# A change to a kernel

A Trainium2 kernel in Tile for eight cores. Each change is traced through the code before it is run; then its result is given, and at the end why.

## The reference

~~~python
import numpy as np
import jax
import jax.numpy as jnp
def _softmax(x, axis=-1):
    return jax.nn.softmax(x, axis=axis)
def _gelu(x):
    return jax.nn.gelu(x, approximate=True)
def _silu(x):
    return jax.nn.silu(x)
def _sigmoid(x):
    return jax.nn.sigmoid(x)
def _layernorm(x, axis=-1, eps=1e-05):
    m = jnp.mean(x, axis=axis, keepdims=True)
    v = jnp.var(x, axis=axis, keepdims=True)
    return (x - m) / jnp.sqrt(v + eps)
def _scatter_add(tgt, idx, src, axis=0):
    return tgt.at[idx].add(src)
def _segment_sum(src, seg, n):
    return jax.ops.segment_sum(src, seg, n)
kernel_name = 'mk_prb_d1_jaxref_r8_2f543c'
def setup_float32(seed: int=0):
    np.random.seed(seed)
    _w = jnp.asarray
    def _L0_attn_setup():
        import jax, jax.numpy as jnp
        import numpy as np
        B, S, HID = (2, 256, 256)
        NH, NKV, HD = (32, 4, 128)
        EPS = 1e-06
        ROPE_THETA = 1000000.0
        def _rms_norm(x, w):
            xf = x.astype(jnp.float32)
            var = jnp.mean(xf * xf, axis=-1, keepdims=True)
            return (w * (xf * jax.lax.rsqrt(var + EPS))).astype(x.dtype)
        def _rope_tables(seq_len, head_dim, dtype):
            inv_freq = 1.0 / ROPE_THETA ** (jnp.arange(0, head_dim, 2, dtype=jnp.float32) / head_dim)
            t = jnp.arange(seq_len, dtype=jnp.float32)
            freqs = jnp.outer(t, inv_freq)
            emb = jnp.concatenate([freqs, freqs], axis=-1)
            return (jnp.cos(emb).astype(dtype), jnp.sin(emb).astype(dtype))
        def _rotate_half(x):
            x1, x2 = jnp.split(x, 2, axis=-1)
            return jnp.concatenate([-x2, x1], axis=-1)
        def _apply_rope(q, k, cos, sin):
            cos = cos[None, None, :, :]
            sin = sin[None, None, :, :]
            q = q * cos + _rotate_half(q) * sin
            k = k * cos + _rotate_half(k) * sin
            return (q, k)
        key = jax.random.key(0)
        ks = jax.random.split(key, 7)
        s = 0.02
        return {'hidden_states': jax.random.normal(ks[0], (B, S, HID), jnp.float32), 'Wq': jax.random.normal(ks[1], (HID, NH * HD), jnp.float32) * s, 'Wk': jax.random.normal(ks[2], (HID, NKV * HD), jnp.float32) * s, 'Wv': jax.random.normal(ks[3], (HID, NKV * HD), jnp.float32) * s, 'Wo': jax.random.normal(ks[4], (NH * HD, HID), jnp.float32) * s, 'q_norm_w': jnp.ones((HD,), jnp.float32), 'k_norm_w': jnp.ones((HD,), jnp.float32)}
    _L0_attn_in = _L0_attn_setup()
    def _L0_ffn_setup():
        import jax, jax.numpy as jnp
        import numpy as np
        BF16 = jnp.bfloat16
        E4M3 = jnp.float8_e4m3fn
        FEATURES = 256
        HIDDEN = 1024
        B, S = (4, 256)
        def _qdot(x, w, out_dtype=BF16):
            return jnp.dot(x.astype(E4M3), w.astype(E4M3), preferred_element_type=out_dtype)
        key = jax.random.key(0)
        k1, k2, k3 = jax.random.split(key, 3)
        x = jax.random.normal(k1, (B, S, FEATURES), dtype=BF16)
        w_gating = jax.random.normal(k2, (2, FEATURES, HIDDEN), dtype=jnp.float32) / np.sqrt(FEATURES)
        w_linear = jax.random.normal(k3, (HIDDEN, FEATURES), dtype=jnp.float32) / np.sqrt(HIDDEN)
        return {'x': x, 'w_gating': w_gating, 'w_linear': w_linear}
    _L0_ffn_in = _L0_ffn_setup()
    _d = {'L0_attn_hidden_states': _L0_attn_in['hidden_states'], 'L0_attn_Wq': _L0_attn_in['Wq'], 'L0_attn_Wk': _L0_attn_in['Wk'], 'L0_attn_Wv': _L0_attn_in['Wv'], 'L0_attn_Wo': _L0_attn_in['Wo'], 'L0_attn_q_norm_w': _L0_attn_in['q_norm_w'], 'L0_attn_k_norm_w': _L0_attn_in['k_norm_w'], 'L0_ffn_w_gating': _L0_ffn_in['w_gating'], 'L0_ffn_w_linear': _L0_ffn_in['w_linear']}
    _x0 = _d['L0_attn_hidden_states']
    _d['L0_attn_hidden_states'] = jax.random.normal(jax.random.fold_in(jax.random.key(0), 1), (4, 512, 256), dtype=_x0.dtype)
    del _x0
    return _d
def reference_float32(L0_attn_hidden_states, L0_attn_Wq, L0_attn_Wk, L0_attn_Wv, L0_attn_Wo, L0_attn_q_norm_w, L0_attn_k_norm_w, L0_ffn_w_gating, L0_ffn_w_linear):
    def _L0_attn_ref(hidden_states, Wq, Wk, Wv, Wo, q_norm_w, k_norm_w):
        import jax, jax.numpy as jnp
        import numpy as np
        B, S, HID = (2, 256, 256)
        NH, NKV, HD = (32, 4, 128)
        EPS = 1e-06
        ROPE_THETA = 1000000.0
        def _rms_norm(x, w):
            xf = x.astype(jnp.float32)
            var = jnp.mean(xf * xf, axis=-1, keepdims=True)
            return (w * (xf * jax.lax.rsqrt(var + EPS))).astype(x.dtype)
        def _rope_tables(seq_len, head_dim, dtype):
            inv_freq = 1.0 / ROPE_THETA ** (jnp.arange(0, head_dim, 2, dtype=jnp.float32) / head_dim)
            t = jnp.arange(seq_len, dtype=jnp.float32)
            freqs = jnp.outer(t, inv_freq)
            emb = jnp.concatenate([freqs, freqs], axis=-1)
            return (jnp.cos(emb).astype(dtype), jnp.sin(emb).astype(dtype))
        def _rotate_half(x):
            x1, x2 = jnp.split(x, 2, axis=-1)
            return jnp.concatenate([-x2, x1], axis=-1)
        def _apply_rope(q, k, cos, sin):
            cos = cos[None, None, :, :]
            sin = sin[None, None, :, :]
            q = q * cos + _rotate_half(q) * sin
            k = k * cos + _rotate_half(k) * sin
            return (q, k)
        b, s, _ = hidden_states.shape
        scaling = HD ** (-0.5)
        q = (hidden_states @ Wq).reshape(b, s, NH, HD)
        k = (hidden_states @ Wk).reshape(b, s, NKV, HD)
        v = (hidden_states @ Wv).reshape(b, s, NKV, HD)
        q = _rms_norm(q, q_norm_w)
        k = _rms_norm(k, k_norm_w)
        q = jnp.transpose(q, (0, 2, 1, 3))
        k = jnp.transpose(k, (0, 2, 1, 3))
        v = jnp.transpose(v, (0, 2, 1, 3))
        cos, sin = _rope_tables(s, HD, q.dtype)
        q, k = _apply_rope(q, k, cos, sin)
        groups = NH // NKV
        k = jnp.repeat(k, groups, axis=1)
        v = jnp.repeat(v, groups, axis=1)
        scores = jnp.einsum('bhqd,bhkd->bhqk', q, k) * scaling
        causal = jnp.tril(jnp.ones((s, s), bool))
        scores = jnp.where(causal[None, None], scores, jnp.finfo(scores.dtype).min)
        attn = jax.nn.softmax(scores.astype(jnp.float32), axis=-1).astype(q.dtype)
        out = jnp.einsum('bhqk,bhkd->bhqd', attn, v)
        out = jnp.transpose(out, (0, 2, 1, 3)).reshape(b, s, NH * HD)
        return out @ Wo
    def _L0_ffn_ref(x, w_gating, w_linear):
        import jax, jax.numpy as jnp
        import numpy as np
        BF16 = jnp.bfloat16
        E4M3 = jnp.float8_e4m3fn
        FEATURES = 256
        HIDDEN = 1024
        B, S = (4, 256)
        def _qdot(x, w, out_dtype=BF16):
            return jnp.dot(x.astype(E4M3), w.astype(E4M3), preferred_element_type=out_dtype)
        ff_gate = _qdot(x, w_gating[0])
        gate_value = jax.nn.gelu(ff_gate)
        ff1 = _qdot(x, w_gating[1])
        activations = gate_value * ff1
        outputs = _qdot(activations, w_linear)
        return outputs
    x = L0_attn_hidden_states
    xn = _layernorm(x, axis=-1)
    x = x + _L0_attn_ref(xn, L0_attn_Wq, L0_attn_Wk, L0_attn_Wv, L0_attn_Wo, L0_attn_q_norm_w, L0_attn_k_norm_w) + _L0_ffn_ref(xn, L0_ffn_w_gating, L0_ffn_w_linear)
    return x
_drawn_inputs = setup_float32
def setup_float32(seed=0):
    import zlib
    import numpy as np
    out = dict(_drawn_inputs(seed))
    spreads = {'L0_attn_q_norm_w': (1.0, 0.6), 'L0_attn_k_norm_w': (1.0, 0.6)}
    factors = {}
    for name, (base, spread) in spreads.items():
        noise = np.random.default_rng([zlib.crc32(name.encode()), seed]).standard_normal(out[name].shape)
        drawn = base * np.exp(spread * noise) if base else spread * noise
        out[name] = jnp.asarray(drawn.astype(out[name].dtype))
    for name, factor in factors.items():
        out[name] = (out[name] * factor).astype(out[name].dtype)
    return out
def setup_inputs():
    return {k: jnp.asarray(v).astype(jnp.bfloat16) for k, v in setup_float32(0).items()}
def reference(**inputs):
    out = reference_float32(**{k: v.astype(jnp.float32) for k, v in inputs.items()})
    return jax.tree.map(lambda v: v.astype(jnp.bfloat16), out)
~~~

## The kernel

This version passes the check below. Parts that the changes do not touch are left out, as marked.

~~~python
from contextlib import ExitStack
import ml_dtypes
import numpy as np
import concourse.tile as tile
from concourse import bass, mybir
from concourse.replica_groups import CoreAddress, get_dma_mask_from_physical, logical_to_physical_core_id
BF = mybir.dt.bfloat16
F32 = mybir.dt.float32
U16 = mybir.dt.uint16
I32 = mybir.dt.int32
ALU = mybir.AluOpType
ACTF = mybir.ActivationFunctionType
ET = mybir.EngineType
P = 128
NT = 4
# ... lines 16 to 32 left out
def _rope():
    inv = (1.0 / 1000000.0 ** (np.arange(0, 128, 2, dtype=np.float32) / 128)).astype(np.float32)
    f = np.outer(np.arange(512, dtype=np.float32), inv).astype(np.float32)
    e = np.concatenate([f, f], -1).T
# ... lines 37 to 45 left out
def kernel(tc: tile.TileContext, ins: dict, outs: list) -> None:
# ... lines 47 to 49 left out
    V, S, G, T, SP = nc.vector, nc.scalar, nc.gpsimd, nc.tensor, nc.sync
    with ExitStack() as ctx:
        cctx = ExitStack()
        cst = ctx.enter_context(tc.tile_pool(name="cst", bufs=1))
        wk = ctx.enter_context(tc.tile_pool(name="wk", bufs=2))
        psQ = ctx.enter_context(tc.tile_pool(name="psQ", bufs=2, space=bass.MemoryType.PSUM))
        psB = ctx.enter_context(tc.tile_pool(name="psB", bufs=1, space=bass.MemoryType.PSUM))
        psS = ctx.enter_context(tc.tile_pool(name="psS", bufs=2, space=bass.MemoryType.PSUM))
        psO = ctx.enter_context(tc.tile_pool(name="psO", bufs=1, space=bass.MemoryType.PSUM))
        psT = ctx.enter_context(tc.tile_pool(name="psT", bufs=1, space=bass.MemoryType.PSUM))
# ... lines 60 to 63 left out
        wv_sb = c([P, 2, 256], BF, "wv_sb")
        rp = c([P, 2, 512], BF, "rp")
        wrow = c([1, 2, 256], BF, "wrow")
        warm = c([P, 512], BF, "warm")
        one = c([1, 1], BF, "one")
# ... lines 69 to 75 left out
        wf = c([P, 4], F32, "wf")
        epsc = c([P, 2], F32, "epsc")
        tabs = [c([P, 2, 512], BF, "tab0"), c([P, 2, 512], BF, "tab1")]
# ... lines 79 to 82 left out
        xT = c([P, 2, 512], BF, "xT")
        xqT = c([P, 2, 512], BF, "xqT")
        kf = c([P, 2, 512], BF, "kf")
        rk = c([P, 2, 4], F32, "rk")
        v1 = c([P, NT, 2, 130], BF, "v1")
        wgq = c([P, 4, 512], BF, "wgq")
        wgm = c([P, 4, 512], BF, "wgm")
        wlq = c([P, 1024], BF, "wlq")
        wlm = c([P, 1024], BF, "wlm")
        gl = c([P, 4, 512], BF, "gl")
        ab = c([P, 4, 512], BF, "ab")
        am = c([P, 4, 512], BF, "am")
# ... lines 95 to 104 left out
        recs = c([P, 16, 4], F32, "recs")
        mines = {qt: c([P, 256], BF, f"mine{qt}") for qt in range(NT)}
        recvs = {qt: c([P, 8, 256], BF, f"recv{qt}") for qt in range(NT)}
# ... lines 108 to 111 left out
        for qt in range(NT - 1, -1, -1):
            for u4 in range(4):
                units.append(dict(kind="q", qt=qt, u4=u4, g=u4 // 2))
        NU = len(units)
        def get(i):
            return units[i] if 0 <= i < NU else None
        def pe_proj(u):
            ps = u["ps"] = psQ.tile([P, 512], F32, name="qps", tag="qps")
            if u["kind"] == "k":
                for k in range(2):
                    T.matmul(ps[:], wk_sb[:, k, u["g"] * P : (u["g"] + 1) * P], xT[:, k, :], start=(k == 0), stop=(k == 1))
            else:
                qt = u["qt"]
                for j in range(4):
                    h = u["u4"] * 4 + j
                    for k in range(2):
                        T.matmul(ps[:, j * P : (j + 1) * P], wq_sb[:, k, h * P : (h + 1) * P], xT[:, k, qt * P : (qt + 1) * P], start=(k == 0), stop=(k == 1))
        def act_evac(u):
            u["qb"] = wk.tile([P, 512], BF, name="qb", bufs=7)
            u["sq"] = wk.tile([P, 512], BF, name="sq", bufs=4)
            u["qs"] = wk.tile([P, 512], BF, name="qs", bufs=6)
            S.copy(out=u["qb"][:], in_=u["ps"][:])
            if not u.get("pool_sq"):
                S.activation(out=u["sq"][:], in_=u["ps"][:], func=ACTF.Square)
            else:
                G.tensor_tensor(out=u["sq"][:], in0=u["qb"][:], in1=u["qb"][:], op=ALU.mult)
            if u.get("pe_swap"):
                return
            SP.dma_start(out=u["qs"][0:64, :], in_=u["qb"][64:128, :])
            SP.dma_start(out=u["qs"][64:128, :], in_=u["qb"][0:64, :])
        def tile_qb(u):
            u["qb"] = wk.tile([P, 512], BF, name="qb", bufs=7)
            return u["qb"][:]
        def tile_sq(u):
            u["sq"] = wk.tile([P, 512], BF, name="sq", bufs=4)
            return u["sq"][:]
        def tab_of(u, i):
            if u["kind"] == "k":
                return v3(tabs[1][:, i, :])
            return tabs[0][:, i, u["qt"] * P : (u["qt"] + 1) * P].unsqueeze(1).to_broadcast([P, 4, P])
        def pe_swap(u):
            u["qs"] = psS.tile([P, 512], F32, name="qsp", tag="s")
            T.matmul(u["qs"][:], swp[:], u["qb"][:], start=True, stop=True)
        def pe_ssq(u, host=None):
            if host is None:
                pool, tag = (psB, "ss") if u["kind"] == "q" else (psT, "tp")
                host = pool.tile([P, 512], F32, name="ssx", tag=tag)[:]
            u["sc"] = host[:, 300:304]
            for j in range(4):
                T.matmul(u["sc"][:, j : j + 1], u["sq"][:, j * P : (j + 1) * P], inv128[:], start=True, stop=True)
        def act_rsqrt(u):
            ln = wk.tile([P, 4], F32, name="ln")
            S.activation(out=ln[:], in_=u["sc"], func=ACTF.Ln, bias=epsc[:, 0:1])
            if u["kind"] == "k":
                dst = rk[:, u["g"], :]
            else:
                u["rq"] = wk.tile([P, 4], BF, name="rq")
                dst = u["rq"][:]
            S.activation(out=dst, in_=ln[:], func=ACTF.Exp, scale=-0.5)
        def pe_bcast(u):
            u["ss"] = psB.tile([P, 512], F32, name="ss", tag="ss")
            for j in range(4):
                T.matmul(u["ss"][:, j * P : (j + 1) * P], u["rq"][:, j : j + 1].to_broadcast([P, P]), ident[:], start=True, stop=True)
        def dve_t(u, eng=None):
            u["t"] = wk.tile([P, 512], BF, name="rt", bufs=6)
            (eng or V).tensor_tensor(out=v3(u["t"][:]), in0=v3(u["qb"][:]), in1=tab_of(u, 0), op=ALU.mult)
        def pool_u(u, eng=None):
            u["u"] = wk.tile([P, 512], BF, name="ru", bufs=4)
            (eng or G).tensor_tensor(out=v3(u["u"][:]), in0=v3(u["qs"][:]), in1=tab_of(u, 1), op=ALU.mult)
        def dve_fin(u, mid=None):
            if u["kind"] == "k":
                V.tensor_tensor(out=kf[:, u["g"], :], in0=u["t"][:], in1=u["u"][:], op=ALU.add)
                return
            V.tensor_tensor(out=u["t"][:], in0=u["t"][:], in1=u["u"][:], op=ALU.add)
            if mid:
                mid()
            u["qf"] = qfs[:, u["qt"] * 4 + u["u4"], :]
            V.tensor_tensor(out=u["qf"], in0=u["t"][:], in1=u["ss"][:], op=ALU.mult)
        def pe_s(u, kt):
            s = psS.tile([P, 512], F32, name="s", tag="s")
            u.setdefault("s", {})[kt] = s
            ks = kfn if u.get("kn") else kf
            T.matmul(s[:], ks[:, u["g"], kt * P : (kt + 1) * P], u["qf"], start=True, stop=True)
        def act_exp(u, kt):
            pt = wk.tile([P, 512], BF, name=f"pt{kt}", tag=f"pt{kt}", bufs=3)
            u.setdefault("pt", {})[kt] = pt
            sc = {} if u.get("kn") else dict(scale=rk[:, u["g"], kt : kt + 1])
            S.activation(out=pt[:], in_=u["s"][kt][:], func=ACTF.Exp, **sc)
        def pool_mask(u):
# ... lines 201 to 223 stand in the diff
                T.transpose(u["tp"][:, j, :], u["on"][:, j * P : (j + 1) * P], ident[:])
        def dve_ot(u, act=False):
            (S.copy if act else V.tensor_copy)(out=oT[:, u["u4"] * 4 : u["u4"] * 4 + 4, u["qt"] * P : (u["qt"] + 1) * P], in_=u["tp"][:])
        def y_mm(y, qt, ffn_part, heads, start, stop):
            jobs = [(act[:, m, qt * P : (qt + 1) * P], wlq[:, m * 256 : (m + 1) * 256]) for m in range(4)] if ffn_part else []
            jobs += [(oT[:, h, qt * P : (qt + 1) * P], wo_sb[:, h, :]) for h in heads]
            for i, (l, r) in enumerate(jobs):
                T.matmul(y, l, r, start=start and i == 0, stop=stop and i == len(jobs) - 1)
        def y_evac(y, qt, first=True):
            if first:
                V.scalar_tensor_tensor(out=mines[qt][:], in0=x_sb[:, qt, :], scalar=0.5, in1=y, op0=ALU.mult, op1=ALU.add)
            else:
                V.tensor_tensor(out=mines[qt][:], in0=mines[qt][:], in1=y, op=ALU.add)
        def y_out(qt, ffn_part=True, heads=range(16), first=True):
            y = psQ.tile([P, 256], F32, name="y", tag="qps")
            y_mm(y[:], qt, ffn_part, heads, True, True)
            y_evac(y[:], qt, first)
        def e4m3_m(m, src):
            V.tensor_scalar(m.bitcast(U16), src.bitcast(U16), 0x7F80, None, ALU.bitwise_and)
            V.tensor_scalar(m, m, 2.0**-6, 24.0, ALU.max, ALU.mult)
# ... lines 244 to 246 left out
        bgq, pbgq = [], []
        def quant2(pairs, pool_sub):
            for dst, src, eb, m in pairs:
                bgq.append(lambda m=m, eb=eb: V.tensor_scalar(m.bitcast(U16), eb.bitcast(U16), 0x7F80, None, ALU.bitwise_and))
            for dst, src, eb, m in pairs:
                bgq.append(lambda m=m: V.tensor_scalar(m, m, 2.0**-6, 24.0, ALU.max, ALU.mult))
            for dst, src, eb, m in pairs:
                bgq.append(lambda dst=dst, src=src, m=m: V.tensor_tensor(out=dst, in0=src, in1=m, op=ALU.add))
                if pool_sub:
                    bgq[-1].then_pool = lambda dst=dst, m=m: G.tensor_tensor(out=dst, in0=dst, in1=m, op=ALU.subtract)
            for dst, src, eb, m in pairs:
                if not pool_sub:
                    bgq.append(lambda dst=dst, src=src, m=m: V.tensor_tensor(out=dst, in0=dst, in1=m, op=ALU.subtract))
        def pop(k=1):
            for _ in range(k):
                if bgq:
                    f = bgq.pop(0)
                    f()
                    if hasattr(f, "then_pool"):
                        pbgq.append(f.then_pool)
        def xq_tr():
            tp = psT.tile([P, NT, 2, P], BF, name="tpq", tag="tp")
            for t in range(NT):
                for k in range(2):
                    T.transpose(tp[:, t, k, :], xq[:, t, k * P : (k + 1) * P], ident[:])
# ... lines 272 to 292 stand in the diff
                if rank:
                    pnc, rid, mask = _to_rank0(arm, rank)
                    cc.remote_dma(recvs[qt][:, rank, :], mines[qt][:], remote_sem=cc.sems[qt], pid=pnc, routing_id=rid, dma_engine_mask=mask)
                else:
                    total = sum(_to_rank0(arm, r)[2].bit_count() for r in range(1, 8))
                    cc.wait_entry_barrier(synchronizes=[recvs[qt][:]])
                    cc.wait_inc(cc.sems[qt], total, acquire=[recvs[qt][:]])
        def check_dens():
            V.tensor_reduce(out=ok[:, 0:1], in_=recs[:].rearrange("p u j -> p (u j)"), op=ALU.max, axis=mybir.AxisListType.X)
            V.tensor_reduce(out=ok[:, 1:2], in_=recs[:].rearrange("p u j -> p (u j)"), op=ALU.min, axis=mybir.AxisListType.X)
            V.tensor_scalar(ok[:, 2:3], ok[:, 0:1], DEN_MAX, None, ALU.is_le)
            V.scalar_tensor_tensor(out=okb[:], in0=ok[:, 1:2], scalar=1.0 / DEN_MAX, in1=ok[:, 2:3], op0=ALU.is_ge, op1=ALU.mult)
            fp = psS.tile([P, 512], F32, name="fp", tag="s")
            T.matmul(fp[0:1, 0:1], okb[:], inv128[:], start=True, stop=True)
            V.tensor_scalar(flag[:], fp[0:1, 0:1].to_broadcast([1, 16]), -128.0, 128.0, ALU.mult, ALU.add)
            cc.remote_dma_broadcast_einops(flags[:], flag[:], remote_sem=cc.sems[NT], repeat="R p f -> S p R f")
        def final(qt, rc, own=True):
            rv = rc[qt][:].rearrange("p (b two) f -> p b two f", two=2)
            fin = wk.tile([P, 4, 256], BF, name="fin")
            if own:
                V.tensor_tensor(out=fin[:, 0, :], in0=mines[qt][:], in1=rc[qt][:, 1, :], op=ALU.add)
                V.tensor_tensor(out=fin[:, 1:4, :], in0=rv[:, 1:4, 0, :], in1=rv[:, 1:4, 1, :], op=ALU.add)
            else:
                V.tensor_tensor(out=fin[:], in0=rv[:, :, 0, :], in1=rv[:, :, 1, :], op=ALU.add)
            SP.dma_start(out=out[:, qt * P : (qt + 1) * P, :].rearrange("b p f -> p b f"), in_=fin[:])
        def k_norm(g):
            rkb = wk.tile([P, 4], BF, name="rkb")
            V.tensor_copy(out=rkb[:], in_=rk[:, g, :])
            bc = psT.tile([P, 512], F32, name="bc", tag="tp")
            for j in range(4):
                T.matmul(bc[:, j * P : (j + 1) * P], rkb[:, j : j + 1].to_broadcast([P, P]), ident[:], start=True, stop=True)
            V.tensor_tensor(out=kfn[:, g, :], in0=kf[:, g, :], in1=bc[:], op=ALU.mult)
        def fallback():
            qff = qfs[:].rearrange("p u n -> p (u n)")
            with tc.For_i(0, 8) as hh:
                for qt in range(NT):
                    for g in range(2):
                        nk = (qt + 1) * P
                        s = psS.tile([P, 512], F32, name="sfb", tag="s")
                        T.matmul(s[:, 0:nk], qff[:, bass.ds(hh * P + (qt * 2048 + g * 1024), P)], kfn[:, g, 0:nk], start=True, stop=True)
                        sf = wk.tile([P, 512], F32, name="sf")
                        V.tensor_copy(out=sf[:, 0:nk], in_=s[:, 0:nk])
                        G.affine_select(out=sf[:, nk - P : nk], in_=sf[:, nk - P : nk], compare_op=ALU.is_ge, fill=-3.0e38, base=0, pattern=[[-1, P]], channel_multiplier=1)
                        nm = wk.tile([P, 2], F32, name="nm")
                        V.tensor_reduce(out=nm[:, 0:1], in_=sf[:, 0:nk], op=ALU.max, axis=mybir.AxisListType.X)
                        V.tensor_scalar(nm[:, 1:2], nm[:, 0:1], -1.0, None, ALU.mult)
                        p = wk.tile([P, 512], BF, name="pfb")
                        S.activation(out=p[:, 0:nk], in_=sf[:, 0:nk], func=ACTF.Exp, bias=nm[:, 1:2])
                        tp = psT.tile([P, 4, P], BF, name="tfb", tag="tp")
                        for kt in range(qt + 1):
# ... lines 343 to 355 stand in the diff
            with tc.For_i(0, NT) as qi:
                y = psT.tile([P, 256], F32, name="yfb", tag="tp")
                for m in range(4):
                    T.matmul(y[:], act[:, m, bass.ds(qi * P, P)], wlq[:, m * 256 : (m + 1) * 256], start=(m == 0), stop=False)
                for h in range(16):
                    T.matmul(y[:], oT[:, h, bass.ds(qi * P, P)], wo_sb[:, h, :], start=False, stop=(h == 15))
                V.scalar_tensor_tensor(out=mine_all[:, bass.ds(qi, 1), :], in0=x_sb[:, bass.ds(qi, 1), :], scalar=0.5, in1=y[:].unsqueeze(1), op0=ALU.mult, op1=ALU.add)
            with tc.collective(replica_groups=GROUP, shared_outs=[recvs[q][:] for q in range(NT)], sems=NT) as cf:
                for qt in range(NT):
                    cf.remote_dma_broadcast_einops(recvs[qt][:], mine_all[:, qt, :], remote_sem=cf.sems[qt], repeat="R p f -> S p R f")
                for qt in range(NT):
                    cf.wait_inc(cf.sems[qt], 16, acquire=[recvs[qt][:]])
            for qt in range(NT):
                final(qt, recvs, own=False)
        with tc.manual_schedule(engines={ET.PE, ET.Activation, ET.DVE, ET.Pool, ET.SP}):
            xv = hid[0].rearrange("(t p) f -> p t f", p=P)
            wqv = ins["L0_attn_Wq"][:, :].rearrange("(c p) n -> p c n", p=P)
            SP.dma_start(out=x_sb[:, 0:2, :], in_=xv[:, 0:2, :])
            for i, nm in ((1, "L0_attn_k_norm_w"), (0, "L0_attn_q_norm_w")):
                w = ins[nm][:].rearrange("(o r d) -> o r d", o=1, r=1).to_broadcast([1, 2, P])
                S.dma_start(out=wrow[:, i, :].rearrange("o (r d) -> o r d", r=2), in_=w)
            SP.dma_start(out=x_sb[:, 2:4, :], in_=xv[:, 2:4, :])
            S.preload_act_table_set("natural_log_exp_and_others")
            SP.dma_start(out=wk_sb[:], in_=ins["L0_attn_Wk"][:, :].rearrange("(c p) n -> p c n", p=P))
            SP.dma_start(out=rp[:], in_=rope[:, :, :])
            for u4 in range(4):
                SP.dma_start(out=wq_sb[:, :, u4 * 512 : (u4 + 1) * 512], in_=wqv[:, :, u4 * 512 : (u4 + 1) * 512])
                if u4 == 0:
                    SP.dma_start(out=wv_sb[:], in_=ins["L0_attn_Wv"][:, :].rearrange("(c p) n -> p c n", p=P))
                if u4 == 1:
                    SP.dma_start(out=wg_sb[:], in_=ins["L0_ffn_w_gating"][:, :, :].rearrange("g (c p) n -> p (g c) n", p=P))
            V.memset(epsc[:, 0:1], EPS_RMS)
            V.memset(epsc[:, 1:2], EPS_LN)
            V.memset(one[:], 1.0)
            V.memset(warm[:], 0.0)
            G.memset(ident[:], 0.0)
            G.affine_select(out=ident[:], in_=ident[:], compare_op=ALU.not_equal, fill=1.0, base=0, pattern=[[-1, P]], channel_multiplier=1)
            G.memset(inv128[:], 1.0 / 128.0)
            G.memset(v1[:, :, :, 128:130], 1.0)
            for qt in range(2):
                G.memset(recvs[qt][:].rearrange("p r f -> p (r f)").bitcast(F32), 0.0)
            G.dma_start(out=wl_sb[:], in_=ins["L0_ffn_w_linear"][:, :].rearrange("(c p) n -> p c n", p=P))
            G.dma_start(out=wo_sb[:], in_=ins["L0_attn_Wo"][:, :].rearrange("(h p) n -> p h n", p=P))
# ... lines 399 to 407 stand in the diff
            sts = [wk.tile([P, 6], F32, name="st", bufs=4) for t in range(NT)]
            for t in range(NT):
                V.bn_stats(out=sts[t][:], in_=x_sb[:, t, :])
            for t in range(NT):
# ... lines 412 to 437 stand in the diff
            tabq(slice(384, 512))
            K0, K1, Q0, Q1, Q2 = units[:5]
            K0["pe_swap"] = Q0["pe_swap"] = True
            K1["pool_sq"] = True
            for u in units[5:9]:
                u["pool_sq"] = True
            for u in units[5:]:
                u["kn"] = True
            pe_proj(K0)
            pe_proj(Q0)
            S.copy(out=tile_qb(K0), in_=K0["ps"][:])
# ... lines 449 to 484 stand in the diff
            def xn_f32(t):
                G.tensor_scalar(xn32[:, t, :], x_sb[:, t, :], mv[:, t, 0:1], rs[:, t : t + 1], ALU.subtract, ALU.mult)
            xbg = lambda: [quant2([(xq[:, t, :], xn32[:, t, :], xnb[:, t, :], xm[:, t, :]) for t in (i, i + 1)], False) for i in (0, 2)]
            for i in (0, 2):
                quant2([(wgq[:, t, :], wg_sb[:, t, :], wg_sb[:, t, :], wgm[:, t, :]) for t in (i, i + 1)], True)
# ... lines 490 to 504 stand in the diff
                u = get(n + 2) if n < NQ else None
                uAs = [get(i) for i in ([n + 5] if n < 4 else [9, 10] if n == 4 else [n + 6]) if i < NU]
                uR = get(n + 4) if n + 4 < NU else None
                uB = get(n + 3) if n + 3 < NU else None
                uD = get(n + 1) if n + 1 >= 2 and n + 1 < NU else None
                uE = get(n) if n >= 2 and n < NU else None
                q = quota.get(n, 0)
                if n == 12:
# ... lines 513 to 552 stand in the diff
                for kt in kts[3:]:
# ... lines 554 to 588 stand in the diff
            check_dens()
            y_mm(yl[:, 0:256], 0, False, range(12, 16), False, True)
            y_evac(yl[:, 0:256], 0)
            send(0)
            for qt in (1, 0):
                final(qt, recvs)
            cc.wait_inc(cc.sems[NT], 16, acquire=[flags[:]])
            V.tensor_reduce(out=flagi[:], in_=flags[:].rearrange("o r f -> o (r f)"), op=ALU.max, axis=mybir.AxisListType.X)
        cctx.close()
        bad = nc.values_load(flagi[0:1, 0:1], min_val=0, max_val=P)
        with tc.If(bad > 0):
            fallback()
~~~

## The check

Each version is built for the chip and then run in the instruction-level simulator with its race detector on. The run must end, and the outputs must be finite and agree with the reference within bounds. A version can fail by a data race, a semaphore race, a deadlock, NaN or inf, wrong values, a read of memory that it has not written, or a refusal by the build. The simulator fills memory that was never written with NaN and refuses most reads of bytes that still belong to an earlier tile. Tile gives a tile its slot at its first write; tiles of one tag take their slots in the order in which the code first writes them, while other ready work may be reordered; a deadlock over slots is found when the kernel is built. The race detector takes semaphore waits and drains, with what follows from them, as order. Queue order serves between TensorE's matmuls and transposes, except in the row-tile case below; on another engine it does not order a compute instruction's write after an earlier compute instruction's read, whatever the distance. It also counts as data races, when nothing orders them, two engines on one PSUM bank and 32-partition quadrant, reads included; two matmuls from different row tiles of one tiling mode into one bank and quadrant; and two Pool instructions in which different Q7 cores both read or both write the same 16 partitions, the cores being counted from each operand's start partition. A wait on an engine's compute instruction covers its earlier compute instructions. Most reads of SBUF or PSUM bytes last written under another tensor's name are refused, padding included.

## Change 1, to the kernel above

~~~diff
--- before.py
+++ after.py
@@ -201,23 +201,24 @@
             pt = u["pt"][u["qt"]]
             G.affine_select(out=pt[:], in_=pt[:], compare_op=ALU.is_ge, fill=0.0, base=0, pattern=[[0, 4], [1, P]], channel_multiplier=-1)
         def pe_pv(u, b):
-            if b == 0:
-                u["o"] = psO.tile([P, 2, 512], F32, name="o", tag="o")
+            o = psO.tile([P, 512], F32, name=f"o{b}", tag=f"o{b}")
+            u.setdefault("o", {})[b] = o
             qt = u["qt"]
             kts = kt_order(qt)[1:] + [qt]
             for j in (2 * b, 2 * b + 1):
                 for i, kt in enumerate(kts):
-                    T.matmul(u["o"][:, b, (j % 2) * 129 : (j % 2) * 129 + 129], u["pt"][kt][:, j * P : (j + 1) * P], v1[:, kt, u["g"], 0:129], start=(i == 0), stop=(i == qt))
+                    T.matmul(o[:, (j % 2) * 129 : (j % 2) * 129 + 129], u["pt"][kt][:, j * P : (j + 1) * P], v1[:, kt, u["g"], 0:129], start=(i == 0), stop=(i == qt))
         def kt_order(qt):
             return [qt] + list(range(qt))
-        def dve_norm(u, mid=None):
-            ov = u["o"][:, :, 0:258].rearrange("p b (j e) -> p b j e", j=2)
-            rec = recs[:, u["qt"] * 4 + u["u4"], :].rearrange("p (b j o) -> p b j o", b=2, o=1)
-            V.reciprocal(out=rec, in_=ov[:, :, :, 128:129])
+        def dve_norm(u, b, mid=None):
+            ov = u["o"][b][:, 0:258].rearrange("p (j e) -> p j e", j=2)
+            rec = recs[:, u["qt"] * 4 + u["u4"], 2 * b : 2 * b + 2].unsqueeze(2)
+            V.reciprocal(out=rec, in_=ov[:, :, 128:129])
             if mid:
                 mid()
-            u["on"] = wk.tile([P, 512], BF, name="on", bufs=3)
-            V.tensor_tensor(out=u["on"][:].rearrange("p (b j d) -> p b j d", b=2, j=2), in0=ov[:, :, :, 0:128], in1=rec.to_broadcast([P, 2, 2, 128]), op=ALU.mult)
+            if b == 0:
+                u["on"] = wk.tile([P, 512], BF, name="on", bufs=3)
+            V.tensor_tensor(out=u["on"][:, b * 256 : b * 256 + 256].rearrange("p (j d) -> p j d", j=2), in0=ov[:, :, 0:128], in1=rec.to_broadcast([P, 2, 128]), op=ALU.mult)
         def pe_tr(u):
             u["tp"] = psT.tile([P, 4, P], BF, name="tpo", tag="tp")
             for j in range(4):
@@ -272,21 +273,20 @@
             V.tensor_copy(out=xqT[:].rearrange("p k (t q) -> p t k q", t=NT), in_=tp[:])
         def ffn():
             S.preload_act_table_set("gelu_apprx_tanh_and_others")
-            go = psO.tile([P, 2, 512], F32, name="go", tag="o")
-            for mp in range(2):
-                for mm in range(2):
-                    m = mp * 2 + mm
-                    gp = psS.tile([P, 512], F32, name="gp", tag="s")[:] if mp == 0 else go[:, mm, :]
-                    for k in range(2):
-                        T.matmul(gp, wgq[:, k, m * P : (m + 1) * P], xqT[:, k, :], start=(k == 0), stop=(k == 1))
-                    S.activation(out=gl[:, m, :], in_=gp, func=ACTF.Gelu_apprx_tanh)
-                for mm in range(2):
-                    m = mp * 2 + mm
-                    up = psQ.tile([P, 512], F32, name="up", tag="qps")
-                    for k in range(2):
-                        T.matmul(up[:], wgq[:, 2 + k, m * P : (m + 1) * P], xqT[:, k, :], start=(k == 0), stop=(k == 1))
-                    V.tensor_tensor(out=ab[:, m, :], in0=gl[:, m, :], in1=up[:], op=ALU.mult)
+            for m in range(4):
+                pool, tag = ((psS, "s"), (psS, "s"), (psO, "o0"), (psO, "o1"))[m]
+                gp = pool.tile([P, 512], F32, name="gp", tag=tag)
+                for k in range(2):
+                    T.matmul(gp[:], wgq[:, k, m * P : (m + 1) * P], xqT[:, k, :], start=(k == 0), stop=(k == 1))
+                S.activation(out=gl[:, m, :], in_=gp[:], func=ACTF.Gelu_apprx_tanh)
             S.preload_act_table_set("natural_log_exp_and_others")
+            for m in range(4):
+                up = psQ.tile([P, 512], F32, name="up", tag="qps")
+                for k in range(2):
+                    T.matmul(up[:], wgq[:, 2 + k, m * P : (m + 1) * P], xqT[:, k, :], start=(k == 0), stop=(k == 1))
+                V.tensor_tensor(out=ab[:, m, :], in0=gl[:, m, :], in1=up[:], op=ALU.mult)
+                if m == 1:
+                    pop(len(bgq))
         def send(qt):
             for arm in tc.SwitchCoreId([ET.Pool], n=NARM):
                 rank = arm.logical % 8
@@ -343,13 +343,13 @@
                             T.transpose(tp[:, kt, :], p[:, kt * P : (kt + 1) * P], ident[:])
                         pt = wk.tile([P, 4, P], BF, name="ptf")
                         V.tensor_copy(out=pt[:, 0 : qt + 1, :], in_=tp[:, 0 : qt + 1, :])
-                        o = psO.tile([P, 2, 512], F32, name="ofb", tag="o")
+                        o = psO.tile([P, 512], F32, name="ofb", tag="o0")
                         for kt in range(qt + 1):
-                            T.matmul(o[:, 0, 0:129], pt[:, kt, :], v1[:, kt, g, 0:129], start=(kt == 0), stop=(kt == qt))
+                            T.matmul(o[:, 0:129], pt[:, kt, :], v1[:, kt, g, 0:129], start=(kt == 0), stop=(kt == qt))
                         rec = wk.tile([P, 1], F32, name="recf")
-                        V.reciprocal(out=rec[:], in_=o[:, 0, 128:129])
+                        V.reciprocal(out=rec[:], in_=o[:, 128:129])
                         on = wk.tile([P, P], BF, name="onf")
-                        V.tensor_scalar(on[:], o[:, 0, 0:128], rec[:], None, ALU.mult)
+                        V.tensor_scalar(on[:], o[:, 0:128], rec[:], None, ALU.mult)
                         to = psT.tile([P, P], BF, name="tof", tag="tp")
                         T.transpose(to[:], on[:], ident[:])
                         V.tensor_copy(out=oT[:, bass.ds(hh + g * 8, 1), qt * P : (qt + 1) * P], in_=to[:].unsqueeze(1))
@@ -399,9 +399,9 @@
             V.tensor_copy(out=swp[:, 0:64], in_=ident[:, 64:128])
             V.tensor_copy(out=swp[:, 64:128], in_=ident[:, 0:64])
             def warm_up(k):
-                wps = psO.tile([P, 2, 512], F32, name="wup", tag="o")
+                wps = [psO.tile([P, 512], F32, name="wup", tag=f"o{i}") for i in range(2)]
                 for i in range(k):
-                    T.matmul(wps[:, i % 2, :], warm[:, 0:P], warm[:], start=True, stop=True)
+                    T.matmul(wps[i % 2][:], warm[:, 0:P], warm[:], start=True, stop=True)
             mv = c([P, NT, 2], F32, "mv")
             rs = c([P, NT], F32, "rs")
             rl = c([P, NT], F32, "rl")
@@ -412,26 +412,27 @@
                 V.bn_aggr(out=mv[:, t, :], in_=sts[t][:])
             S.activation(out=rl[:], in_=mv[:, :, 1], func=ACTF.Ln, bias=epsc[:, 1:2])
             S.activation(out=rs[:], in_=rl[:], func=ACTF.Exp, scale=-0.5)
-            warm_up(12)
-            wps = psT.tile([P, 512], F32, name="wps", tag="tp")
-            for i in (1, 0):
+            warm_up(7)
+            for i, (pool, tag) in ((1, (psT, "tp")), (0, (psB, "ss"))):
+                wps = pool.tile([P, 512], F32, name="wps", tag=tag)
                 for j in range(2):
-                    T.matmul(wps[:, 2 * i + j : 2 * i + j + 1], wrow[:, i, 64 * j : 64 * j + P], one[:], start=True, stop=True)
+                    T.matmul(wps[:, j : j + 1], wrow[:, i, 64 * j : 64 * j + P], one[:], start=True, stop=True)
+                if i:
+                    V.tensor_scalar(wf[:, 2:4], wps[:, 0:2], 128.0**-0.5, None, ALU.mult)
+                    warm_up(2)
+            for j in range(2):
+                S.activation(out=tabs[1][:, j, :], in_=rp[:, j, :], func=ACTF.Copy, scale=wf[:, 2 + j : 3 + j])
             for t in range(NT):
                 V.tensor_scalar(xnb[:, t, :], x_sb[:, t, :], mv[:, t, 0:1], rs[:, t : t + 1], ALU.subtract, ALU.mult)
-                if t == 1:
-                    V.tensor_scalar(wf[:, 2:4], wps[:, 2:4], 128.0**-0.5, None, ALU.mult)
-                    V.tensor_copy(out=wf[:, 0:2], in_=wps[:, 0:2])
-            for t, (pool, tag) in enumerate(((psT, "tp"), (psS, "s"), (psS, "s"), (psB, "ss"))):
+            V.tensor_copy(out=wf[:, 0:2], in_=wps[:, 0:2])
+            for t, (pool, tag) in enumerate(((psT, "tp"), (psS, "s"), (psS, "s"), (psQ, "qps"))):
                 tp = pool.tile([P, 2, P], BF, name="tpx", tag=tag)
                 for k in range(2):
                     T.transpose(tp[:, k, :], xnb[:, t, k * P : (k + 1) * P], ident[:])
-                if t % 2:
+                if t != 2:
                     V.tensor_copy(out=xT[:, :, t * P : (t + 1) * P], in_=tp[:])
                 else:
                     S.copy(out=xT[:, :, t * P : (t + 1) * P], in_=tp[:])
-            for j in range(2):
-                S.activation(out=tabs[1][:, j, :], in_=rp[:, j, :], func=ACTF.Copy, scale=wf[:, 2 + j : 3 + j])
             def tabq(cs):
                 for j in range(2):
                     G.tensor_scalar(tabs[0][:, j, cs], rp[:, j, cs], wf[:, j : j + 1], None, ALU.mult)
@@ -449,36 +450,33 @@
             S.copy(out=tile_qb(Q0), in_=Q0["ps"][:])
             S.activation(out=tile_sq(Q0), in_=Q0["ps"][:], func=ACTF.Square)
             pe_swap(K0)
-            dve_t(K0, G)
+            dve_t(K0)
             pool_u(K0, V)
             pe_swap(Q0)
+            dve_t(Q0, G)
+            pool_u(Q0, V)
             pe_ssq(Q0)
             act_rsqrt(Q0)
             S.activation(out=tile_sq(K0), in_=K0["ps"][:], func=ACTF.Square)
             pe_proj(Q1)
-            dve_t(Q0)
             dve_fin(K0)
-            pool_u(Q0, V)
             pe_bcast(Q0)
             dve_fin(Q0)
             pe_ssq(K0)
             act_rsqrt(K0)
             act_evac(Q1)
-            tabq(slice(0, 384))
-            vp = psO.tile([P, 2, 512], F32, name="vp", tag="o")
+            tabq(slice(256, 384))
+            vp = [psO.tile([P, 512], F32, name="vp", tag=f"o{i}") for i in range(2)]
             for kt in range(4):
                 for k in range(2):
-                    T.matmul(vp[:, kt // 2, (kt % 2) * 256 : (kt % 2) * 256 + 256], xT[:, k, kt * P : (kt + 1) * P], wv_sb[:, k, :], start=(k == 0), stop=(k == 1))
-            pe_proj(K1)
-            pe_ssq(Q1)
-            pe_proj(Q2)
-            act_evac(K1)
-            act_evac(Q2)
+                    T.matmul(vp[kt // 2][:, (kt % 2) * 256 : (kt % 2) * 256 + 256], xT[:, k, kt * P : (kt + 1) * P], wv_sb[:, k, :], start=(k == 0), stop=(k == 1))
             dve_t(Q1)
             for half in range(2):
-                V.tensor_copy(out=v1[:, half * 2 : half * 2 + 2, :, 0:128], in_=vp[:, half, :].rearrange("p (t g d) -> p t g d", t=2, g=2))
-            dve_t(K1)
-            dve_t(Q2)
+                V.tensor_copy(out=v1[:, half * 2 : half * 2 + 2, :, 0:128], in_=vp[half][:].rearrange("p (t g d) -> p t g d", t=2, g=2))
+            def early(u):
+                pe_proj(u)
+                act_evac(u)
+                dve_t(u)
             def k1_rest():
                 pool_u(K1, V)
                 dve_fin(K1)
@@ -490,15 +488,15 @@
             xbg()
             wlf = wl_sb[:].rearrange("p a n -> p (a n)")
             halves = [slice(0, 512), slice(512, 1024)]
-            XQ_AT, FFN_AT = 8, 8
+            XQ_AT, FFN_AT = 7, 8
             y_at = {
-                6: [lambda: y_out(3, ffn_part=False)],
+                7: [lambda: y_out(3, ffn_part=False)],
                 10: [lambda: y_out(2, ffn_part=False)],
-                13: [lambda: y_out(3, heads=(), first=False)],
-                14: [lambda: y_out(2, heads=(), first=False), lambda: y_out(1)],
+                13: [lambda: y_out(3, heads=(), first=False), lambda: y_out(2, heads=(), first=False)],
+                14: [lambda: y_out(1)],
             }
             send_at = {14: [3, 2], 16: [1]}
-            quota = {1: 3, 2: 4, 3: 4, 4: 4, 5: 4, 6: 5, 7: 5, 8: 4, 9: 6, 10: 6, 11: 6, 12: 6}
+            quota = {1: 3, 2: 4, 3: 4, 4: 4, 5: 4, 6: 5, 7: 4, 9: 5, 10: 5, 11: 4, 12: 4}
             NQ = NU - 2
             cc = None
             for n in range(NQ + 2):
@@ -513,40 +511,45 @@
                     cc = cctx.enter_context(tc.collective(replica_groups=GROUP, shared_outs=[r[:] for r in (*recvs.values(), flags)], sems=NT + 1))
                 if n == 0:
                     pool_u(uB)
-                if uB and n == 0:
-                    act_rsqrt(uB)
+                    pe_ssq(uB)
                 kts = kt_order(u["qt"]) if u else []
                 for kt in kts[:2]:
                     pe_s(u, kt)
                     act_exp(u, kt)
                     if kt == u["qt"]:
                         pool_mask(u)
+                if n == 0:
+                    act_rsqrt(uB)
+                    early(K1)
+                    early(Q2)
                 if uR:
                     pool_u(uR)
+                for f in y_at.get(n, []):
+                    f()
+                if n in (2, 5):
+                    tabq(slice(128, 256) if n == 2 else slice(0, 128))
                 if n < 4:
                     xn_f32(n)
                 while pbgq:
                     pbgq.pop(0)()
                 if 9 <= n < 11:
                     G.memset(recvs[n - 7][:].rearrange("p r f -> p (r f)").bitcast(F32), 0.0)
-                for uA in uAs:
+                for uA in uAs if n else []:
                     pe_proj(uA)
                     act_evac(uA)
-                if n == 0:
-                    pe_ssq(K1)
-                    act_rsqrt(K1)
                 if uB:
                     pe_bcast(uB)
                     dve_fin(uB, pop if q > 0 else None)
                     if q > 1:
                         pop()
-                for uA in uAs:
+                for uA in uAs if n else []:
                     dve_t(uA)
                 for kt in kts[2:3]:
                     pe_s(u, kt)
                     act_exp(u, kt)
                 if uD:
                     pe_pv(uD, 0)
+                    dve_norm(uD, 0, pop if q > 2 else None)
                 if uE:
                     pe_tr(uE)
                     dve_ot(uE, n >= 9)
@@ -554,35 +557,35 @@
                     pe_s(u, kt)
                     act_exp(u, kt)
                 if n == 0:
+                    early(uAs[0])
+                    pe_ssq(K1)
+                    act_rsqrt(K1)
                     k1_rest()
                 if n in (1, 2):
                     k_norm(n - 1)
                 if uD:
                     pe_pv(uD, 1)
+                if uD:
+                    dve_norm(uD, 1)
                 if uR:
-                    pe_ssq(uR, uD["o"][:, 0, :] if uD else None)
+                    pe_ssq(uR, uD["o"][0] if uD else None)
                     act_rsqrt(uR)
-                if uD:
-                    dve_norm(uD, pop if q > 2 else None)
                 pop(max(0, q - 3))
                 if n == XQ_AT:
-                    xq_tr()
-                if n == FFN_AT:
                     pop(len(bgq))
                     while pbgq:
                         pbgq.pop(0)()
+                    xq_tr()
+                if n == FFN_AT:
+                    quant2([(wlq[:, h], wlf[:, h], wlf[:, h], wlm[:, h]) for h in halves], False)
                     ffn()
-                    quant2([(act[:, m, :], ab[:, m, :], ab[:, m, :], am[:, m, :]) for m in range(2)], False)
-                    quant2([(act[:, m, :], ab[:, m, :], ab[:, m, :], am[:, m, :]) for m in range(2, 4)], False)
-                    quant2([(wlq[:, h], wlf[:, h], wlf[:, h], wlm[:, h]) for h in halves], False)
-                for f in y_at.get(n, []):
-                    f()
+                    quant2([(act[:, m, :], ab[:, m, :], ab[:, m, :], am[:, m, :]) for m in range(2)], True)
+                    quant2([(act[:, m, :], ab[:, m, :], ab[:, m, :], am[:, m, :]) for m in range(2, 4)], True)
                 if n == 17:
                     final(3, recvs)
                     final(2, recvs)
-                if n in send_at:
-                    for qt in send_at[n]:
-                        send(qt)
+                for qt in send_at.get(n, []):
+                    send(qt)
                 if n == NQ:
                     yl = psQ.tile([P, 512], F32, name="yl", tag="qps")
                     y_mm(yl[:, 0:256], 0, True, range(12), True, False)
~~~

### Trace

1. Diff, in order.
- `pe_pv`, `dve_norm`: one two-bank psO tile becomes two one-bank tiles, tags `o0` and `o1`. The norm runs per half, and `on` is made at b == 0.
- `ffn`: gates in psS, psS, `o0`, `o1`; all four Gelus precede the ups; the queue is popped at m == 1.
- Fallback `ofb` and `warm_up`: tags `o0`/`o1`.
- Prologue: `wps` split over psT and psB, `tabs[1]` scaled earlier, fourth `tpx` in psQ.
- Startup: K0/Q0 rope work changes engine; `tabq` is cut into pieces; `vp` is split; K1, Q2 and unit 5 go through `early`.
- Loop: `XQ_AT` 7, new `y_at` and `quota`, y work moved up, `act` quantised with a Pool subtract.

2. PSUM space. psQ 2, psB 1, psS 2, psT 1, and psO with two tags of 2 KiB at bufs=1 make 8 banks, the size of PSUM. `tpx` in psQ is 512 bytes and fits its tag. No new SBUF tile appears.

3. Does the half norm cover the same elements? For b = 0, `rec = recs[:, .., 0:2].unsqueeze(2)` is [P,2,1] against `ov[:, :, 128:129]`, also [P,2,1]; the product covers `on` 0:256. b = 1 covers `recs` 2:4 and `on` 256:512. Each `tensor_tensor` has a single PSUM input. `pe_tr` reads `on` one trip later, as uE, after both halves.

4. Does `pe_ssq(uR, uD["o"][0])` collide with the norm in the `o0` bank? It writes columns 300:304 after `pe_pv(uD, 0)` has closed its groups, so the `first_mm` clearing costs nothing. `dve_norm(uD, 0)` reads 0:258 earlier in program order, and `act_rsqrt` reads after. Tile serialises any same-bank pair of two engines within a tensor, so Vector read, matmul write and Scalar read form a chain. The Trainium skill puts the hazard at bank × quadrant, and this chain covers it. The next trip's `o0` waits for `act_rsqrt`, which precedes that trip's exps on Scalar; no cycle.

5. Prologue. In the loop, i = 1 writes psT columns 0:2 and Vector reads them into `wf[:, 2:4]`; `warm_up(2)` uses its own local `wps`; i = 0 writes psB. After the loop `wps` is the i = 0 tile, so `wf[:, 0:2]` gets the q weights, as intended. Scalar's `tabs[1]` waits only on `wf[:, 2:4]`, which Vector issues before `xnb`. `tpx` t = 0 waits for that same read. Evacuations: Vector t = 0, 1, 3, Scalar t = 2; all of `xT` is written.

6. psQ at startup: `tpx3`, K0, Q0 (waits for the Vector copy), Q1 (waits for Q0's Square). That Square precedes `act_rsqrt(Q0)`, and `pe_ssq(Q0)` needs it; on TensorE this comes before `pe_proj(Q1)`. Closed. K1 takes K0's slot, Q2 takes Q1's, unit 5 takes K1's after its Scalar copy.

7. Engine moves: `dve_t(Q0, G)` reads `qb` and `tabs[0]`, both SBUF, so GpSimd is legal. `pool_u(Q0, V)` reads the PSUM `qsp` on Vector. `tabq(384:512)` precedes on Pool.

8. Are the `tabs[0]` columns written before use? Units 2–5 are qt 3, 6–9 qt 2, 10–13 qt 1, 14–17 qt 0. 256:384 is written before the loop, unit 6 reads at n = 1. 128:256 is written at n = 2, unit 10 reads at n = 4. 0:128 is written at n = 5, unit 14 reads at n = 8. Closed.

9. Trip n = 0: u = Q0, uB = Q1, uR = Q2, uAs = [5]. `pe_ssq(Q1)` in psB waits for `dve_fin(Q0)`. Scalar does two exps, then `act_rsqrt(Q1)`, then evacuates K1 and Q2. `pool_u(Q2)` follows its evacuation. `pe_bcast(Q1)` waits for the rsqrt. After the last scores come unit 5, `pe_ssq(K1)` in psT, `k1_rest`, then `pe_ssq(Q2)` in psB after `dve_fin(Q1)`. Is any ring short? `sq` (4) goes Q0, K0, Q1, K1, Q2, 5: Q2 and 5 reuse slots whose sums are done. `ru` (4): K0, Q0, Q1, Q2, then K1 reuses K0's. `rt` (6), `qs` (6) and `qb` (7) do not wrap in this trip. K1's `kf` and `rk` are first needed by unit 4 at n = 2.

10. Does `xq` finish before `xq_tr`? Queue: 2×6 for weights plus 2×8 for x = 28. Quotas 1–6 give 24 and n = 7 gives 4; the flush empties Vector and Pool parts before the transpose. `xn32` is ready by n = 3, and its first reader comes after the 12 weight items, at n = 4 or later.

11. n = 8: eight `wlq` items are queued, then `ffn`. gp 2 waits for `act_rsqrt` on `o0`, gp 3 for `dve_norm(.., 1)` on `o1`; both are earlier on their engines. Up 2 waits for Vector's product 0, which needs a Gelu already issued. At m == 1, `pop(len(bgq))` runs all eight, so `wlq` is written. The exp table returns after the fourth Gelu.

12. Is `act` complete when y reads it at n = 13? The queue holds 12 items. n = 9 pops five: two ands, two scale steps, one add (m0). n = 10 pops five: add m1, two ands, two scale steps. n = 11 pops adds m2 and m3. Pool subtracts: m0 at n = 10, m1 at n = 11, m2 and m3 at n = 12, since `while pbgq` precedes each trip's pops. At n = 13, `y_at` runs before `while pbgq`, but nothing remains there. All operands are SBUF.

13. Moved y work: qt 3 heads end at n = 5, read at n = 7; qt 2 end at n = 9, read at n = 10; qt 1 end at n = 13, read at n = 14. At n = 13 two y tiles use psQ, with no projections left (uA would be 19). `send(3)` and `send(2)` come at the end of n = 14, after both adds; `send(1)` at 16. `yl` at n = 16 reads heads 0–11, transposed by then.

14. `vp` halves go to `o0` and `o1`, each two closed groups of 256 columns; Vector evacuates both ahead of `pe_pv` at n = 1. The fallback reads only `ofb` columns it wrote.

15. Forecast: no fault found. The riskiest new access is the y matmul of n = 13 reading Pool-subtracted `act`, closed by `while pbgq` at n = 12. The slot chains also close. Some collective lines are left out, but no changed line reorders them. A pass is expected.

Verdict before the run: it passes the check (chance of passing: 84 in 100).

### Result

The version passed the check.

## Why change 1 passed

A near version gave wrong values:

~~~text
AssertionError: relative error 8.402427e-01 > 2e-2
assert 0.8402426734077227 < 0.02
~~~

From that version to this one:

~~~diff
--- before.py
+++ after.py
@@ -582,4 +582,9 @@
                     quant2([(act[:, m, :], ab[:, m, :], ab[:, m, :], am[:, m, :]) for m in range(2)], True)
                     quant2([(act[:, m, :], ab[:, m, :], ab[:, m, :], am[:, m, :]) for m in range(2, 4)], True)
+                if n == 17:
+                    final(3, recvs)
+                    final(2, recvs)
+                for qt in send_at.get(n, []):
+                    send(qt)
                 if n == NQ:
                     yl = psQ.tile([P, 512], F32, name="yl", tag="qps")
~~~

The near version differs at the end of the trip, where the change moves the y work earlier, rewrites the send loop and keeps the finals as they were. The main tail only runs `send(0)` and `for qt in (1, 0): final(qt, recvs)`. So tiles 3, 2 and 1 depend on `for qt in send_at.get(n, []): send(qt)` with `send_at = {14: [3, 2], 16: [1]}`, and tiles 3 and 2 of the output also on the `n == 17` block. Outside the conditional fallback, nothing else printed writes those rows of `out`.

The near version lacked exactly these lines. Tiles 3 and 2 then get no store on the normal path, and tile 1 is summed from the core's own `mines[1]` and the `recvs[1]` that `G.memset` zeroed, since no core sends it. The message, a finite relative error of 0.84, names no rows; but the two versions differ in these lines alone, and in the code their absence spoils these three of the four row tiles. No count was announced for the missing sends, so nothing hung.

In the passing version each `send(qt)` follows its y adds (tiles 3 and 2 finish at n = 13, tile 1 at n = 14). On the receiving core `cc.wait_inc(..., acquire=[recvs[qt][:]])` makes the later `final` reads wait. That rule is settled for the tools; the missing stores follow from the code. The new half-norm banks and `act` subtracts are also ordered, as traced.

On a chip. No chip run of this version is shown, and a pass in the simulator leaves that open.

The trace in hindsight. Step 13 came nearest: it places `send(3)` and `send(2)` at n = 14 and `send(1)` at 16, after their adds. It does not follow the data on to `final(3, recvs)` and `final(2, recvs)`, the only stores of those tiles on the normal path, which the near version lacks together with the sends; step 15 instead calls the y matmul of n = 13 the riskiest access.

Step 5 is false in "waits only on `wf[:, 2:4]`": the `tabs[1]` activations also read `rp`, so they wait for its load too. The outcome is unaffected.

Step 15 leans on unseen lines for the collective. The pass bears out, at the build, that the slot rings of step 9 close and, in the simulator, that the queues of steps 10 to 12 finish in time; the counts themselves follow from the code.

To carry over. When end-of-loop work is regrouped in a kernel that sends its tiles piecewise, list for every tile its one send and its one final store, and check that each still stands after the tile's last add.
